# A change to a kernel

A Trainium2 kernel in raw Bass. Each change is traced through the code before it is run; then its result is given, and at the end why.

## The inputs

From the reference program:

~~~python
kernel_name = 'mk_rec_standalone_d1_rec_r8_8570af'
_drawn_inputs = setup_inputs
def setup_inputs(seed: int=0):
    np.random.seed(seed)
    _w = jnp.asarray
    def _rec_inputs():
        import jax
        import jax.numpy as jnp
        _rk = jax.random.key(seed)
        r_x = -0.000611745 + 1.00059 * jax.random.normal(jax.random.fold_in(_rk, 1), (512, 39, 32), jnp.float32)
        return r_x
    r_x = _rec_inputs()
    def _L0_rec_setup():
        import jax, jax.numpy as jnp
        import numpy as np
        LAYER_SIZE = [200, 200, 200]
        SPLIT_HALF = True
        key = jax.random.key(seed)
        ks = jax.random.split(key, 8)
        B, F0, D = (256, 39, 32)
        field_nums = [F0]
        for i, s in enumerate(LAYER_SIZE):
            field_nums.append(s // 2 if SPLIT_HALF and i != len(LAYER_SIZE) - 1 else s)
        inp = {'x': jax.random.normal(ks[0], (B, F0, D), dtype=jnp.float32)}
        for i, s in enumerate(LAYER_SIZE):
            fan_in = field_nums[i] * F0
            scale = float(np.sqrt(6.0 / (fan_in + s)))
            inp[f'W{i}'] = jax.random.uniform(ks[1 + i], (fan_in, s), dtype=jnp.float32, minval=-scale, maxval=scale)
            inp[f'b{i}'] = jnp.zeros((s,), dtype=jnp.float32)
        return inp
    _L0_rec_all = _L0_rec_setup()
    _L0_rec_in = {k: v for k, v in _L0_rec_all.items() if k in ('W0', 'W1', 'W2', 'b0', 'b1', 'b2')}
    del _L0_rec_all
    return {'r_x': r_x, 'L0_rec_W0': _L0_rec_in['W0'], 'L0_rec_W1': _L0_rec_in['W1'], 'L0_rec_W2': _L0_rec_in['W2'], 'L0_rec_b0': _L0_rec_in['b0'], 'L0_rec_b1': _L0_rec_in['b1'], 'L0_rec_b2': _L0_rec_in['b2']}
def setup_inputs(seed=0):
    import zlib
    import numpy as np
    out = dict(_drawn_inputs(seed))
    spreads = {'L0_rec_b0': (0.0, 0.1), 'L0_rec_b1': (0.0, 0.1), 'L0_rec_b2': (0.0, 0.1)}
    factors = {}
    for name, (base, spread) in spreads.items():
        noise = np.random.default_rng([zlib.crc32(name.encode()), seed]).standard_normal(out[name].shape)
        drawn = base * np.exp(spread * noise) if base else spread * noise
        out[name] = jnp.asarray(drawn.astype(out[name].dtype))
    for name, factor in factors.items():
        out[name] = (out[name] * factor).astype(out[name].dtype)
    return out
~~~

## The kernel

This version passes the check below. Parts that the changes do not touch are left out, as marked.

~~~python
from contextlib import ExitStack
import concourse.bass as bass
from concourse import mybir
F32 = mybir.dt.float32
F32R = mybir.dt.float32r
ALU = mybir.AluOpType
ACT = mybir.ActivationFunctionType
P = 128
B, F, D = 512, 39, 32
O = 200
HID = 100
T = P
TILES = B // P
UNITS = TILES * D
SHIFTS = 3
L0_ONES = SHIFTS * F
L0_ROWS = L0_ONES + 1
L0_PAIRS = (F + 1) // 2
L0_CHUNKS = -(-L0_PAIRS // SHIFTS)
XROWS = F + SHIFTS * L0_CHUNKS - 1
NEAR = 13
REST = F - NEAR
WRAP = 20
Q = 4
BLOCKS = 10
FIELDS = Q * BLOCKS
WRAP_BLOCKS = 5
X_BANKS = 3
X_PER_BANK = 4
X_STORES = 2 * Q
MAIN = 96
TAIL = HID - MAIN
CHUNKS = 31
GROUP = 8
GROUPS = 4
TAIL_M = 7
TAIL_CHUNKS = -(-F // TAIL_M)
TAIL_ROWS = TAIL_M * TAIL
ONES_ROW = MAIN + TAIL_ROWS
TAIL_AT = GROUP * (GROUPS - 1)
WHOLE = 1
RING, LOW_RING = 3, 4
PERIOD = 2 * GROUPS + 1
NEW = 64
OUT_COLS = 4 * HID
PLACES = {0: (0, 1), 1: (1, 2), 2: (2, 4)}
HEAD, LOOP_END, LOOP = 5, D - 3, 4
def group_chunks(g):
    return min(GROUP, CHUNKS - GROUP * g)
def split_from(layer, g):
    return WHOLE if (layer, g) == (2, 0) else 0
def split_chunks(layer, g):
    return group_chunks(g) - split_from(layer, g)
def first(n):
    if isinstance(n, int):
        if n == 0:
            return 2
        return PERIOD * n - 2 - max(0, n - (UNITS - 2))
    return PERIOD * n - 2
def ended(n):
    return n + 3
def layers_ended(r, d):
    return (1, 2) if r == TILES - 1 and d >= D - 2 else (0, 2)
def cin_kernel(nc, r_x, W0, W1, W2, b0, b1, b2, out):
    x, w0 = r_x.tensor, W0.tensor
    xt = nc.dram_tensor("x_by_unit", [UNITS, XROWS, T], F32)
    w0c = nc.dram_tensor("w0_columns_again", [REST, REST + WRAP, O], F32)
    w0r = nc.dram_tensor("w0_rows_again", [REST + WRAP, REST, O], F32)
    xt_t, w0c_t, w0r_t = xt.ap().tensor, w0c.ap().tensor, w0r.ap().tensor
    with ExitStack() as ctx:
        def sb(name, shape, dt=F32):
            return ctx.enter_context(nc.sbuf_tensor(name, shape, dt))
        def banks(name, n):
            return ctx.enter_context(nc.psum_tensor(name, [P, n, 512], F32))
        def sem(name):
            return ctx.enter_context(nc.semaphore(name))
        w_split = {0: sb("w_split0", [P, L0_CHUNKS, 2 * O], F32R),
                   1: sb("w_split1", [P, CHUNKS, 2 * O], F32R),
                   2: sb("w_split2", [P, CHUNKS - WHOLE, 2 * O], F32R)}
        w_whole = sb("w_whole", [P, WHOLE, O])
        xb = [sb(f"xb{i}", [P, CHUNKS, T]) for i in range(2)]
        x_left = sb("x_left", [P, T])
        x_right = sb("x_right", [P, L0_CHUNKS, T])
        STAGED = GROUP * O
        HID2_AT, HID1_AT, HID_END = 0, 2 * STAGED, 2 * STAGED + 2 * GROUPS * T
        mixed = sb("mixed", [P, HID_END])
        hid = {2: mixed[:, HID2_AT:HID2_AT + 2 * GROUPS * T].rearrange("p (i g t) -> p i g t", i=2, t=T),
               1: mixed[:, HID1_AT:HID_END].rearrange("p (i g t) -> p i g t", i=2, t=T)}
        z_both = sb("z", [P, WHOLE * T + RING * GROUP * T])
        z_whole = z_both[:, 0:WHOLE * T]
        z = z_both[:, WHOLE * T:].rearrange("p (r e) -> p r e", r=RING)
        z_high = [sb(f"z_high{i}", [P, GROUP * T], F32R) for i in range(RING)]
        z_low = [sb(f"z_low{i}", [P, GROUP * T], F32R) for i in range(LOW_RING)]
        s = sb("s", [P, 4, 2, P])
        half = sb("half", [P, 2, 2, HID])
        half2 = half[:, 0, :, :]
        ident = s[:, 2, 0, :]
        direct = sb("direct", [P, 4, HID])
        fresh_direct = sb("fresh_direct", [P, 4, HID])
        acc = banks("acc", 3)
        turned = banks("turned", 1)
        x_turned = banks("x_turned", X_BANKS)
# ... lines 103 to 112 left out
        w_in = [sem(f"w_in{g}") for g in range(2 * GROUPS)]
        W_COUNT = [32] * (GROUPS - 1) + [16 * (3 + TAIL)]
# ... lines 115 to 120 left out
        pair_sum = sem("pair_sum")
        w_high_done = sem("w_high_done")
        w_low_done = sem("w_low_done")
        w_whole_in = sem("w_whole_in")
        whole_used = sem("whole_used")
        product = sem("product")
        high = sem("high")
        low = sem("low")
        freed = sem("freed")
        half_in, half2_in = sem("half_in"), sem("half2_in")
        s_in, s2_in = sem("s_in"), sem("s2_in")
        tail_dup = sem("tail_dup")
        turned_in = sem("turned_in")
        hid_in = {l: sem(f"hid{l}_in") for l in (1, 2)}
        relu_in = sem("relu_in")
        direct_in, direct_new, direct_begun = sem("direct_in"), sem("direct_new"), sem("direct_begun")
        o_out = [sem(f"o_out{l}") for l in range(3)]
        block = ctx.enter_context(nc.Block())
        def stage(l, g):
            at, n = g % 2 * STAGED, split_chunks(l, g)
            return mixed[:, at:at + n * O].rearrange("p (c o) -> p c o", o=O)
        z_all = z_both
        pair_w, pair_w2 = (z_all[:, i * L0_CHUNKS * O:(i + 1) * L0_CHUNKS * O].rearrange("p (c o) -> p c o", o=O) for i in range(2))
        def x_tile(r):
            at = HID_END - FIELDS * D if r == 0 else HID2_AT + 2 * GROUPS * T
            return mixed[:, at:at + FIELDS * D]
        def xts(r):
            return x_tile(r).rearrange("p (k t) -> p k t", t=T)
        HALVES = 2
        DVE_FIRST, DVE_END = HALVES * Q, HALVES * Q + 5
        def repeat(number):
            u, h, q = number // (HALVES * Q), number // Q % HALVES, number % Q
            n = len(range(4 * Q * h + q, min(CHUNKS, 4 * Q * (h + 1)), Q))
            return u, h, q, n, x_turned[0:MAIN, number % X_BANKS, :]
        def repeat_copy(number):
            u, h, q, n, came = repeat(number)
            at = 4 * Q * h + q
            return xb[u][0:MAIN, at:at + Q * (n - 1) + 1:Q, :], came[:, 0:n * T].rearrange("p (k t) -> p k t", t=T)
        def wait_repeat(queue, number):
            if DVE_FIRST <= number < DVE_END:
                queue.wait_ge(repeats_dve, number - DVE_FIRST + 1)
            else:
                queue.wait_ge(repeats_act, number + 1 - (DVE_END - DVE_FIRST if number >= DVE_END else 0))
        def xb_count(u):
            return 16 * (u + 1) if isinstance(u, int) and u < 2 else 32 * u
        def piece(l, g):
            at = GROUP * g + split_from(l, g) - (WHOLE if l == 2 else 0)
            return w_split[l][:, at:at + split_chunks(l, g), :]
        def load_w(queue, l, g, w, bias):
            k = GROUPS * (l - 1) + g
            skip, n = split_from(l, g), split_chunks(l, g)
            a = GROUP * g + skip
            wt, row = w.tensor, HID * O
            st = stage(l, g)
            if skip:
                queue.dma_start(w_whole[0:MAIN, :, :], bass.AP(wt, 0, [[O, MAIN], [row, skip], [1, O]])).then_inc(w_whole_in, 16)
                queue.dma_start(w_whole[MAIN:P, :, :], bass.AP(wt, CHUNKS * row, [[O, P - MAIN], [row, skip], [1, O]])).then_inc(w_whole_in, 16)
            queue.dma_start(st[0:MAIN, :, :], bass.AP(wt, a * row, [[O, MAIN], [row, n], [1, O]])).then_inc(w_in[k], 16)
            if g < GROUPS - 1:
                queue.dma_start(st[MAIN:P, :, :],
                                bass.AP(wt, (CHUNKS + skip) * row + 32 * g * O, [[O, P - MAIN], [row, n], [1, O]])).then_inc(w_in[k], 16)
            else:
                queue.wait_ge(stage_ready, l)
                full = F // TAIL_CHUNKS
                at = MAIN + TAIL * full
                for t in range(TAIL):
                    queue.dma_start(st[MAIN + t:at:TAIL, 0:TAIL_CHUNKS, :],
                                    bass.AP(wt, (MAIN + t) * O, [[TAIL_CHUNKS * row, full], [row, TAIL_CHUNKS], [1, O]])).then_inc(w_in[k], 16)
                queue.dma_start(st[at:at + TAIL, 0:F - TAIL_CHUNKS * full, :],
                                bass.AP(wt, TAIL_CHUNKS * full * row + MAIN * O, [[O, TAIL], [row, F - TAIL_CHUNKS * full], [1, O]]))\
                     .then_inc(w_in[k], 16)
                queue.dma_start(st[ONES_ROW:ONES_ROW + 1, 0, :], bass.AP(bias.tensor, 0, [[O, 1], [1, O]])).then_inc(w_in[k], 16)
        @block.sync
        def _(sp):
            def load_x(r):
                at = r * (P * F * D)
                tile = x_tile(r)
                sp.dma_start(tile[:, 0:F * D], bass.AP(x, at, [[F * D, P], [1, F * D]])).then_inc(x_in, 16)
                sp.dma_start(tile[:, F * D:FIELDS * D], bass.AP(x, at, [[F * D, P], [1, D]])).then_inc(x_in, 16)
# ... lines 200 to 208 left out
            def load_pairs(u):
                for k in range(SHIFTS):
                    at = slice(k * F, (k + 1) * F)
                    sp.dma_start(x_left[at, :], bass.AP(xt_t, u * (XROWS * T), [[T, F], [1, T]])).then_inc(pairs_in, 16)
                    sp.dma_start(x_right[at, :, :],
                                 bass.AP(xt_t, u * (XROWS * T) + k * T, [[T, F], [SHIFTS * T, L0_CHUNKS], [1, T]]))\
                      .then_inc(pairs_in, 16)
            def load_xb(u, par, g):
                n = group_chunks(g)
                sp.dma_start(xb[par][0:MAIN, GROUP * g:GROUP * g + n, :].rearrange("p c t -> p (c t)"),
                             bass.AP(xt_t, u * (XROWS * T) + GROUP * g * T, [[0, MAIN], [1, n * T]])).then_inc(xb_in[g], 16)
                load_xb_rest(u, par, g)
# ... lines 221 to 289 left out
            def send(l, r, n):
                a, b = PLACES[l]
                if n < UNITS:
                    sp.wait_ge(direct_in, 16 * n - 16)
                else:
                    sp.wait_ge(direct_begun, n - UNITS + 4)
                sp.dma_start(bass.AP(out.tensor, r * (P * OUT_COLS) + a * HID, [[OUT_COLS, P], [1, (b - a) * HID]]),
                             direct[:, a:b, :].rearrange("p h o -> p (h o)")).then_inc(o_out[l], 16)
            def period(r, d, n):
                at = first(n)
                layer0 = layers_ended(r, d)[0] == 0
                at2 = at + GROUPS + (1 if layer0 else 0)
                if d == D - 1:
                    send(0, r, n - 1)
                if d == 1 and r > 0:
                    send(1, r - 1, n - 1)
                if d == 2 and r > 0:
                    send(2, r - 1, n - 1)
                if d == 2 and r < TILES - 1:
                    if r == 0:
                        sp.wait_ge(w_low_done, 1 + 2 * GROUPS)
                    load_x(r + 1)
                if not (r == TILES - 1 and d >= D - 3):
                    sp.wait_ge(product, at + GROUPS + 1)
                    load_pairs(n + 3)
                for g in range(GROUPS):
                    if not (r == TILES - 1 and d == D - 1):
                        sp.wait_ge(product, at2 + g + 1)
                        load_xb(n + 1, 1 - d % 2, g)
                if d == HEAD - 1 and r < TILES - 1:
                    store_x(r + 1)
                    sp.wait_ge(xt_done, 16 * X_STORES * (r + 2))
# ... lines 322 to 334 left out
        def _(pool):
            pool.sem_inc(freed, RING)
            nc.gpsimd.memset(ident, 0.0).then_inc(consts_step, 1)
            nc.gpsimd.memset(s[:, 0:2, 0, HID + TAIL_ROWS - TAIL:P], 1.0).then_inc(consts, 1)
            pool.wait_ge(consts_step, 1)
            nc.gpsimd.affine_select(out=ident, in_=ident, compare_op=ALU.not_equal, fill=1.0,
                                    base=0, pattern=[[-1, P]], channel_multiplier=1).then_inc(consts, 1)
            for l in range(1, 3):
                pool.wait_ge(w_low_done, 4 * l - 1)
                nc.gpsimd.memset(stage(l, GROUPS - 1)[MAIN:P, :, :], 0.0).then_inc(stage_ready, 1)
            def add(a, b):
                return pool.dma_start(direct[:, a:b, :].rearrange("p l o -> p (l o)"), fresh_direct[:, a:b, :].rearrange("p l o -> p (l o)"),
                                      accum_op=ALU.add)
            def fresh(l, r):
                a, b = PLACES[l]
                if r > 0:
                    pool.wait_ge(o_out[l], 16 * r)
                pool.dma_start(direct[:, a:b, :].rearrange("p l o -> p (l o)"), fresh_direct[:, a:b, :].rearrange("p l o -> p (l o)"))\
                    .then_inc(direct_new, 16)
            def period(r, d, n):
                pool.wait_ge(relu_in, n - 1)
                if n == 2:
                    pool.wait_ge(direct_begun, 3)
                else:
                    pool.wait_ge(direct_in, 16 * n - 32)
                if d == D - 1:
                    if r < TILES - 1:
                        fresh(0, r + 1)
                    add(1, 4).then_inc(direct_in, 16)
                elif d == 0:
                    if r > 0:
                        pool.wait_ge(direct_new, NEW * (r - 1) + 32)
                    add(0, 4).then_inc(direct_in, 16)
                elif d == 1:
                    add(0, 1).then_inc(direct_new, 16)
                    fresh(1, r)
                    add(2, 4).then_inc(direct_in, 16)
                elif d == 2:
                    if r > 0:
                        pool.wait_ge(direct_new, NEW * r)
                    fresh(2, r)
                    add(0, 2).then_inc(direct_in, 16)
                else:
                    if d == 3:
                        pool.wait_ge(direct_new, NEW * r + 16)
                    add(0, 4).then_inc(direct_in, 16)
            for n in range(2, UNITS):
                period(n // D, n % D, n)
        @block.vector
        def _(dve):
            def low_w(i, w, st):
                dve.wait_ge(w_high_done, i + 1)
                nc.vector.tensor_tensor(w[:, :, O:2 * O], st, w[:, :, 0:O].bitcast(F32), ALU.subtract).then_inc(w_low_done, 1)
            def low_piece(i, l, g):
                low_w(i, piece(l, g), stage(l, g))
            def ones(i):
                nc.vector.memset(xb[i][MAIN:P, TAIL_AT:CHUNKS, :], 1.0).then_inc(ones_set, 1)
            def slot_read(number):
                if not isinstance(number, int) or number >= RING:
                    dve.wait_ge(low, number - RING + 1)
            def product0(u, number, slot):
                slot_read(number)
                dve.wait_ge(pairs_in, 96 * (u + 1))
                left = x_left[0:L0_ROWS, :].unsqueeze(1).to_broadcast([L0_ROWS, L0_CHUNKS, T])
                dst = z[0:L0_ROWS, slot % RING, 0:L0_CHUNKS * T].rearrange("p (c t) -> p c t", t=T)
                nc.vector.tensor_tensor(dst, left, x_right[0:L0_ROWS, :, :], ALU.mult).then_inc(product, 1)
            def product12(layer, u, par, g, number, slot):
                slot_read(number)
                if g == 0:
                    dve.wait_ge(hid_in[layer], u + 1)
                if layer == 1:
                    dve.wait_ge(xb_in[g], xb_count(u))
                    if isinstance(u, int) and u == 0 and g == 0:
                        wait_repeat(dve, HALVES * Q - 1)
                    if isinstance(u, int) and u == 1 and g == 0:
                        wait_repeat(dve, DVE_END - 1)
                        wait_repeat(dve, 2 * HALVES * Q - 1)
                n, c0 = group_chunks(g), GROUP * g
                dst = z[:, slot % RING, 0:n * T].rearrange("p (c t) -> p c t", t=T)
                left = hid[layer][:, par, g, :].unsqueeze(1).to_broadcast([P, n, T])
                if split_from(layer, g):
                    if not (isinstance(u, int) and u == 0):
                        dve.wait_ge(whole_used, u)
                    dst = z_both[:, 0:n * T].rearrange("p (c t) -> p c t", t=T)
                    if slot % RING:
                        nc.vector.tensor_tensor(dst[:, 0:WHOLE, :], left[:, 0:WHOLE, :], xb[par][:, 0:WHOLE, :], ALU.mult)
                        n, c0 = n - WHOLE, WHOLE
                        dst = z[:, slot % RING, 0:n * T].rearrange("p (c t) -> p c t", t=T)
                        left = left[:, WHOLE:, :]
                nc.vector.tensor_tensor(dst, left, xb[par][:, c0:c0 + n, :], ALU.mult).then_inc(product, 1)
            def lows(number, slot, rows, n):
                dve.wait_ge(high, number + 1)
                if not isinstance(number, int) or number >= LOW_RING:
                    dve.wait_ge(freed, number + 1 - (LOW_RING - RING))
                nc.vector.tensor_tensor(z_low[slot % LOW_RING][0:rows, 0:n * T], z[0:rows, slot % RING, 0:n * T],
                                        z_high[slot % RING][0:rows, 0:n * T].bitcast(F32), ALU.subtract).then_inc(low, 1)
            def sums(a, b, step, added):
                dve.wait_ge(half_in, step)
                if isinstance(added, int) and added < 4:
                    dve.wait_ge(direct_begun, added)
                elif added is not None:
                    dve.wait_ge(relu_in, added - 3)
                nc.vector.tensor_tensor(s[:, a:b, :, 0:HID], acc[:, a:b, 0:O].rearrange("p l (h o) -> p l h o", o=HID),
                                        half[:, a:b, :, :], ALU.add).then_inc(s_in, 1)
            def sums2(u):
                dve.wait_ge(half2_in, u + 1)
                if isinstance(u, int) and u == 0:
                    dve.wait_ge(direct_begun, 3)
                else:
                    dve.wait_ge(relu_in, min(u, UNITS - 2) if isinstance(u, int) else u)
                nc.vector.tensor_tensor(s[:, 2:4, 1, 0:HID], acc[:, 2, 0:O].rearrange("p (h o) -> p h o", o=HID),
                                        half2, ALU.add).then_inc(s2_in, 1)
            def fresh(a, b):
                return nc.vector.tensor_scalar(direct[:, a:b, :], s[:, a:b, 1, 0:HID], 0.0, None, ALU.max)
            def add(a, b):
                return nc.vector.scalar_tensor_tensor(direct[:, a:b, :], s[:, a:b, 1, 0:HID], 0.0, direct[:, a:b, :], ALU.max, ALU.add)
            nc.vector.memset(pair_w, 0.0).then_inc(cleared, 1)
            nc.vector.memset(pair_w2, 0.0).then_inc(cleared, 1)
            nc.vector.memset(x_left[MAIN:P, :], 1.0).then_inc(ones_l0, 1)
            nc.vector.memset(x_right[MAIN:P, :, :], 1.0).then_inc(ones_l0, 1)
            ones(0)
            ones(1)
            for number in range(DVE_FIRST, DVE_END):
                to, came = repeat_copy(number)
                dve.wait_ge(repeated, number + 1)
                nc.vector.tensor_copy(to, came).then_inc(repeats_dve, 1)
            dve.wait_ge(pairs_w_in, 16 * 13)
            nc.vector.tensor_tensor(pair_w[0:L0_ROWS, :, :], pair_w[0:L0_ROWS, :, :], pair_w2[0:L0_ROWS, :, :], ALU.add)\
# ... lines 463 to 508 left out
            dve.wait_ge(s_in, ended(0))
            dve.wait_ge(direct_begun, 2)
            add(0, 1)
            fresh(1, 2).then_inc(direct_begun, 1)
            lows(at + 5, at + 5, P, split_chunks(2, 0))
            product12(2, 0, 0, 2, at + 7, at + 7)
            lows(at + 6, at + 6, P, group_chunks(1))
            product12(2, 0, 0, 3, at + 8, at + 8)
# ... lines 517 to 519 left out
            def period(r, d, n, base, sl):
                par = d % 2
                final = (r, d) == (TILES - 1, D - 1)
                a, b = layers_ended(r, d)
                def slot(p):
                    return sl + p
                product12(1, n, par, 0, base, slot(0))
                lows(base - 1, slot(-1), P, group_chunks(3))
                product12(1, n, par, 1, base + 1, slot(1))
                lows(base, slot(0), P, group_chunks(0))
                product12(1, n, par, 2, base + 2, slot(2))
                lows(base + 1, slot(1), P, group_chunks(1))
                product12(1, n, par, 3, base + 3, slot(3))
                lows(base + 2, slot(2), P, group_chunks(2))
                sums2(n - 2)
                q = 4
                if a == 0:
                    product0(n + 2, base + 4, slot(4))
                if a == 0:
                    lows(base + 3, slot(3), P, group_chunks(3))
                    q = 5
                product12(2, n - 1, 1 - par, 0, base + q, slot(q))
                if a == 0:
                    lows(base + 4, slot(4), L0_ROWS, L0_CHUNKS)
                else:
                    lows(base + 3, slot(3), P, group_chunks(3))
                product12(2, n - 1, 1 - par, 1, base + q + 1, slot(q + 1))
                lows(base + q, slot(q), P, split_chunks(2, 0))
                product12(2, n - 1, 1 - par, 2, base + q + 2, slot(q + 2))
                if final:
                    sums(a, b, ended(n), n + 2)
                lows(base + q + 1, slot(q + 1), P, group_chunks(1))
                product12(2, n - 1, 1 - par, 3, base + q + 3, slot(q + 3))
                lows(base + q + 2, slot(q + 2), P, group_chunks(2))
                if not final:
                    sums(a, b, ended(n), n + 2)
# ... lines 556 to 565 left out
            at = first(UNITS)
            lows(at - 1, at - 1, P, group_chunks(3))
            product12(2, UNITS - 1, 1, 0, at, at)
            sums2(UNITS - 2)
            for g in range(1, GROUPS):
                product12(2, UNITS - 1, 1, g, at + g, at + g)
                lows(at + g - 1, at + g - 1, P, split_chunks(2, g - 1))
            lows(at + 3, at + 3, P, group_chunks(3))
            dve.wait_ge(s_in, ended(UNITS - 1))
            dve.wait_ge(s2_in, UNITS - 1)
            dve.wait_ge(direct_in, 16 * (UNITS - 2))
            add(1, 4).then_inc(direct_begun, 1)
            dve.wait_ge(direct_begun, 4)
            sums2(UNITS - 1)
            dve.wait_ge(s2_in, UNITS)
            add(2, 4).then_inc(direct_begun, 1)
        @block.scalar
        def _(act):
            def highs(number, slot, rows, n):
                act.wait_ge(freed, number + 1)
                act.wait_ge(product, number + 1)
                nc.scalar.activation(z_high[slot % RING][0:rows, 0:n * T], z[0:rows, slot % RING, 0:n * T], ACT.Copy).then_inc(high, 1)
            def second_half(a, b, last):
                act.wait_ge(freed, RING + last + 1)
                nc.scalar.activation(half[:, a:b, :, :], acc[:, a:b, O:2 * O].rearrange("p l (h o) -> p l h o", o=HID), ACT.Copy)\
                  .then_inc(half_in, 1)
            def second_half2(last):
                act.wait_ge(freed, RING + last + 1)
                nc.scalar.activation(half2, acc[:, 2, O:2 * O].rearrange("p (h o) -> p h o", o=HID), ACT.Copy)\
                  .then_inc(half2_in, 1)
            def dup(a, b, step):
                act.wait_ge(s_in, step)
                nc.scalar.activation(s[:, a:b, 0, HID:HID + TAIL_ROWS - TAIL].rearrange("p l (j q) -> p l j q", q=TAIL),
                                     s[:, a:b, 0, MAIN:HID].unsqueeze(2).to_broadcast([P, b - a, TAIL_M - 1, TAIL]), ACT.Copy).then_inc(tail_dup, 1)
            def hidden(l, u, par, step):
                h, t = hid[l + 1][:, par, :, :], turned[:, 0, l * P:(l + 1) * P]
                act.wait_ge(turned_in, step)
                nc.scalar.activation(h[0:MAIN, :, :], t[0:MAIN, :].unsqueeze(1).to_broadcast([MAIN, GROUPS, T]), ACT.Relu)
                nc.scalar.activation(h[MAIN:P, GROUPS - 1, :], t[MAIN:P, :], ACT.Relu)
                for g in range(GROUPS - 1):
                    last = nc.scalar.activation(h[MAIN:P, g, :], t[32 * g:32 * (g + 1), :], ACT.Relu)
                last.then_inc(hid_in[l + 1], 1)
            def relu_direct(r, d, n):
                a = 1 if (r, d) == (TILES - 1, D - 1) else 0
                act.wait_ge(s_in, ended(n - 1))
                act.wait_ge(s2_in, n - 1)
                if not (isinstance(n, int) and n == 2):
                    act.wait_ge(direct_in, 16 * n - 32)
                if d in (0, 2) and r > 0:
                    act.wait_ge(direct_new, NEW * (r - 1) + 32 if d == 0 else NEW * r)
                if d == 3:
                    act.wait_ge(direct_new, NEW * r + 16)
                nc.scalar.activation(fresh_direct[:, a:4, :], s[:, a:4, 1, 0:HID], ACT.Relu).then_inc(relu_in, 1)
            def turned_x(r, bank):
                n = min(X_PER_BANK, BLOCKS - X_PER_BANK * bank)
                act.wait_ge(x_turned_in, X_BANKS * (r + 1))
                nc.scalar.activation(xts(r)[:, X_PER_BANK * bank:X_PER_BANK * bank + n, :],
                                     x_turned[:, bank, 0:n * T].rearrange("p (k t) -> p k t", t=T), ACT.Copy).then_inc(xts_in, 1)
            def high_w(w, st):
                nc.scalar.activation(w[:, :, 0:O], st, ACT.Copy).then_inc(w_high_done, 1)
            def high_piece(l, g):
                act.wait_ge(w_in[GROUPS * (l - 1) + g], W_COUNT[g])
                high_w(piece(l, g), stage(l, g))
            for bank in range(X_BANKS):
                turned_x(0, bank)
            def repeated_x(a, b):
                for number in range(a, b):
                    to, came = repeat_copy(number)
                    act.wait_ge(repeated, number + 1)
                    nc.scalar.activation(to, came, ACT.Copy).then_inc(repeats_act, 1)
# ... lines 636 to 669 left out
            highs(at + 4, at + 4, L0_ROWS, L0_CHUNKS)
            act.wait_ge(w_low_done, 8)
            hidden(1, 0, 0, ended(0))
            hidden(0, 2, 0, ended(0))
            highs(at + 5, at + 5, P, split_chunks(2, 0))
            highs(at + 6, at + 6, P, group_chunks(1))
            second_half(0, 2, at + 4)
            highs(at + 7, at + 7, P, group_chunks(2))
# ... lines 678 to 680 left out
            def period(r, d, n, base, sl):
                par = d % 2
                final = (r, d) == (TILES - 1, D - 1)
                turn = d == HEAD - 1 and r < TILES - 1
                a, b = layers_ended(r, d)
                def slot(p):
                    return sl + p
                highs(base, slot(0), P, group_chunks(0))
                highs(base + 1, slot(1), P, group_chunks(1))
                highs(base + 2, slot(2), P, group_chunks(2))
                second_half2(base - 1)
                hidden(1, n - 1, 1 - par, ended(n - 1))
                highs(base + 3, slot(3), P, group_chunks(3))
                q = 4
                if a == 0:
                    highs(base + 4, slot(4), L0_ROWS, L0_CHUNKS)
                    q = 5
                if not final:
                    hidden(0, n + 1, 1 - par, ended(n - 1))
                relu_direct(r, d, n)
                highs(base + q, slot(q), P, split_chunks(2, 0))
                if turn:
                    for bank in range(X_BANKS):
                        turned_x(r + 1, bank)
                highs(base + q + 1, slot(q + 1), P, group_chunks(1))
                if final:
                    second_half(a, b, base + q - 1)
                highs(base + q + 2, slot(q + 2), P, group_chunks(2))
                if final:
                    dup(a, b, ended(n))
                else:
                    second_half(a, b, base + q - 1)
                highs(base + q + 3, slot(q + 3), P, group_chunks(3))
                if not final:
                    dup(a, b, ended(n))
# ... lines 716 to 724 left out
                    period(r, d, n, first(n), first(n))
            at = first(UNITS)
            hidden(1, UNITS - 1, 1, ended(UNITS - 1))
            second_half2(at - 1)
            for g in range(GROUPS):
                highs(at + g, at + g, P, split_chunks(2, g))
            act.wait_ge(s2_in, UNITS - 1)
            second_half2(at + 3)
        @block.tensor
        def _(pe):
            def multiply(layer, number, slot, g=0):
                c0, n = (0, L0_CHUNKS) if layer == 0 else (GROUP * g + split_from(layer, g), split_chunks(layer, g))
                rows, chunks = (L0_ROWS, L0_CHUNKS) if layer == 0 else (P, CHUNKS)
                a = acc[:, layer, :]
                if split_from(layer, g):
                    pe.wait_ge(product, number + 1)
                    for c in range(WHOLE):
                        used = nc.tensor.matmul(a[:, 0:O], z_whole[:, c * T:(c + 1) * T], w_whole[:, c, :], start=(c == 0), stop=False,
                                                skip_group_check=True)
                    used.then_inc(whole_used, 1)
                pe.wait_ge(low, number + 1)
                for c in range(c0, c0 + n):
                    tok = slice((c - c0) * T, (c - c0 + 1) * T)
                    w = w_split[layer][0:rows, c - (WHOLE if layer == 2 else 0), :]
                    nc.tensor.matmul(a[:, 0:2 * O], z_high[slot % RING][0:rows, tok], w, start=(c == 0), stop=False, skip_group_check=True)
                    last = nc.tensor.matmul(a[:, 0:O], z_low[slot % LOW_RING][0:rows, tok], w[:, 0:O], start=False, stop=(c == chunks - 1),
                                            skip_group_check=True)
                last.then_inc(freed, 1)
            def transpose(a, b, step):
                pe.wait_ge(tail_dup, step)
                if a == 0 and not (isinstance(step, int) and step < 2):
                    pe.wait_ge(hid_in[1], step - 1)
                if b == 2 and not (isinstance(step, int) and step < 4):
                    pe.wait_ge(hid_in[2], step - 3)
                for l in range(a, b):
                    last = nc.tensor.transpose(turned[:, 0, l * P:(l + 1) * P], s[:, l, 0, :], ident)
                last.then_inc(turned_in, 1)
            def turn_x(r):
                pe.wait_ge(x_in, 32 * (r + 1))
                if r > 0:
                    pe.wait_ge(xts_in, X_BANKS * r)
                for k in range(BLOCKS):
                    bank, j = k // X_PER_BANK, k % X_PER_BANK
                    t = nc.tensor.transpose(x_turned[:, bank, j * T:(j + 1) * T], x_tile(r)[:, k * P:(k + 1) * P], ident)
                    if j == X_PER_BANK - 1 or k == BLOCKS - 1:
                        t.then_inc(x_turned_in, 1)
# ... lines 771 to 786 left out
            for g in range(GROUPS):
                pe.wait_ge(w_low_done, 2 + g)
                multiply(1, at + g, at + g, g)
                if g == 1:
                    transpose(0, 1, 2)
            multiply(0, at + GROUPS, at + GROUPS)
            at = first(1)
            pe.wait_ge(s_in, ended(0))
            multiply(1, at, at, 0)
            multiply(1, at + 1, at + 1, 1)
            transpose(0, 2, ended(0))
            multiply(1, at + 2, at + 2, 2)
            multiply(1, at + 3, at + 3, 3)
            multiply(0, at + 4, at + 4)
            pe.wait_ge(w_whole_in, 32)
            for g in range(GROUPS):
                pe.wait_ge(w_low_done, 2 + GROUPS + g)
                multiply(2, at + 5 + g, at + 5 + g, g)
            transpose(0, 2, ended(1))
            def period(r, d, n, base, sl):
                final = (r, d) == (TILES - 1, D - 1)
                a, b = layers_ended(r, d)
                def slot(p):
                    return sl + p
                pe.wait_ge(s_in, ended(n - 1))
                multiply(1, base, slot(0), 0)
                multiply(1, base + 1, slot(1), 1)
                if d == HEAD - 1 and r < TILES - 1:
                    turn_x(r + 1)
                multiply(1, base + 2, slot(2), 2)
                multiply(1, base + 3, slot(3), 3)
                q = 4
                if a == 0:
                    multiply(0, base + 4, slot(4))
                    q = 5
                pe.wait_ge(s2_in, n - 1)
                for g in range(GROUPS):
                    if final and g == 2:
                        transpose(a, b, ended(n))
                    multiply(2, base + q + g, slot(q + g), g)
                if not final:
                    transpose(a, b, ended(n))
# ... lines 829 to 836 left out
                    n = r * D + d
                    period(r, d, n, first(n), first(n))
            at = first(UNITS)
            pe.wait_ge(s2_in, UNITS - 1)
            for g in range(GROUPS):
                multiply(2, at + g, at + g, g)
_INS = ["r_x", "L0_rec_W0", "L0_rec_W1", "L0_rec_W2", "L0_rec_b0", "L0_rec_b1", "L0_rec_b2"]
_OUTS = [((B, OUT_COLS), "float32")]
def kernel(**inputs):
# ... lines 846 to 851 left out
    for name in _INS:
        a = _np.ascontiguousarray(inputs[name])
        arrays[f"in_{name}_dram"] = a
        args.append(nc.dram_tensor(f"in_{name}_dram", a.shape, _mybir.dt.from_np(a.dtype), kind="ExternalInput").ap())
    for i, (shape, dtype) in enumerate(_OUTS):
        dt = _mybir.dt.from_np(_np.dtype(dtype))
        args.append(nc.dram_tensor(f"out_{i}_dram", shape, dt, kind="ExternalOutput").ap())
# ... lines 859 to 862 left out
~~~

## The check

Each version is built for the chip and then run in the instruction-level simulator with its race detector on. The run must end, and the outputs must be finite and agree with the reference within bounds. A version can fail by a data race, a semaphore race, a deadlock, NaN or inf, wrong values, a read of memory that it has not written, or a refusal by the build. The simulator fills memory that was never written with NaN and refuses most reads of bytes that still belong to an earlier tile. The race detector takes semaphore waits and drains, with what follows from them, as order. Queue order serves between TensorE's matmuls and transposes, except in the row-tile case below; on another engine it does not order a compute instruction's write after an earlier compute instruction's read, whatever the distance. It also counts as data races, when nothing orders them, two engines on one PSUM bank and 32-partition quadrant, reads included; two matmuls from different row tiles of one tiling mode into one bank and quadrant; and two Pool instructions in which different Q7 cores both read or both write the same 16 partitions, the cores being counted from each operand's start partition. A wait on an engine's compute instruction covers its earlier compute instructions. Most reads of SBUF or PSUM bytes last written under another tensor's name are refused, padding included.

## Change 1, to the kernel above

~~~diff
--- before.py
+++ after.py
@@ -38,7 +38,6 @@
 TAIL_ROWS = TAIL_M * TAIL
 ONES_ROW = MAIN + TAIL_ROWS
 TAIL_AT = GROUP * (GROUPS - 1)
-WHOLE = 1
 RING, LOW_RING = 3, 4
 PERIOD = 2 * GROUPS + 1
 NEW = 64
@@ -47,10 +46,6 @@
 HEAD, LOOP_END, LOOP = 5, D - 3, 4
 def group_chunks(g):
     return min(GROUP, CHUNKS - GROUP * g)
-def split_from(layer, g):
-    return WHOLE if (layer, g) == (2, 0) else 0
-def split_chunks(layer, g):
-    return group_chunks(g) - split_from(layer, g)
 def first(n):
     if isinstance(n, int):
         if n == 0:
@@ -76,8 +71,7 @@
             return ctx.enter_context(nc.semaphore(name))
         w_split = {0: sb("w_split0", [P, L0_CHUNKS, 2 * O], F32R),
                    1: sb("w_split1", [P, CHUNKS, 2 * O], F32R),
-                   2: sb("w_split2", [P, CHUNKS - WHOLE, 2 * O], F32R)}
-        w_whole = sb("w_whole", [P, WHOLE, O])
+                   2: sb("w_split2", [P, CHUNKS, 2 * O], F32R)}
         xb = [sb(f"xb{i}", [P, CHUNKS, T]) for i in range(2)]
         x_left = sb("x_left", [P, T])
         x_right = sb("x_right", [P, L0_CHUNKS, T])
@@ -86,9 +80,8 @@
         mixed = sb("mixed", [P, HID_END])
         hid = {2: mixed[:, HID2_AT:HID2_AT + 2 * GROUPS * T].rearrange("p (i g t) -> p i g t", i=2, t=T),
                1: mixed[:, HID1_AT:HID_END].rearrange("p (i g t) -> p i g t", i=2, t=T)}
-        z_both = sb("z", [P, WHOLE * T + RING * GROUP * T])
-        z_whole = z_both[:, 0:WHOLE * T]
-        z = z_both[:, WHOLE * T:].rearrange("p (r e) -> p r e", r=RING)
+        z_all = sb("z", [P, RING * GROUP * T])
+        z = z_all.rearrange("p (r e) -> p r e", r=RING)
         z_high = [sb(f"z_high{i}", [P, GROUP * T], F32R) for i in range(RING)]
         z_low = [sb(f"z_low{i}", [P, GROUP * T], F32R) for i in range(LOW_RING)]
         s = sb("s", [P, 4, 2, P])
@@ -96,7 +89,6 @@
         half2 = half[:, 0, :, :]
         ident = s[:, 2, 0, :]
         direct = sb("direct", [P, 4, HID])
-        fresh_direct = sb("fresh_direct", [P, 4, HID])
         acc = banks("acc", 3)
         turned = banks("turned", 1)
         x_turned = banks("x_turned", X_BANKS)
@@ -121,8 +113,6 @@
         pair_sum = sem("pair_sum")
         w_high_done = sem("w_high_done")
         w_low_done = sem("w_low_done")
-        w_whole_in = sem("w_whole_in")
-        whole_used = sem("whole_used")
         product = sem("product")
         high = sem("high")
         low = sem("low")
@@ -137,9 +127,8 @@
         o_out = [sem(f"o_out{l}") for l in range(3)]
         block = ctx.enter_context(nc.Block())
         def stage(l, g):
-            at, n = g % 2 * STAGED, split_chunks(l, g)
+            at, n = g % 2 * STAGED, group_chunks(g)
             return mixed[:, at:at + n * O].rearrange("p (c o) -> p c o", o=O)
-        z_all = z_both
         pair_w, pair_w2 = (z_all[:, i * L0_CHUNKS * O:(i + 1) * L0_CHUNKS * O].rearrange("p (c o) -> p c o", o=O) for i in range(2))
         def x_tile(r):
             at = HID_END - FIELDS * D if r == 0 else HID2_AT + 2 * GROUPS * T
@@ -164,21 +153,16 @@
         def xb_count(u):
             return 16 * (u + 1) if isinstance(u, int) and u < 2 else 32 * u
         def piece(l, g):
-            at = GROUP * g + split_from(l, g) - (WHOLE if l == 2 else 0)
-            return w_split[l][:, at:at + split_chunks(l, g), :]
+            return w_split[l][:, GROUP * g:GROUP * g + group_chunks(g), :]
         def load_w(queue, l, g, w, bias):
             k = GROUPS * (l - 1) + g
-            skip, n = split_from(l, g), split_chunks(l, g)
-            a = GROUP * g + skip
+            n, a = group_chunks(g), GROUP * g
             wt, row = w.tensor, HID * O
             st = stage(l, g)
-            if skip:
-                queue.dma_start(w_whole[0:MAIN, :, :], bass.AP(wt, 0, [[O, MAIN], [row, skip], [1, O]])).then_inc(w_whole_in, 16)
-                queue.dma_start(w_whole[MAIN:P, :, :], bass.AP(wt, CHUNKS * row, [[O, P - MAIN], [row, skip], [1, O]])).then_inc(w_whole_in, 16)
             queue.dma_start(st[0:MAIN, :, :], bass.AP(wt, a * row, [[O, MAIN], [row, n], [1, O]])).then_inc(w_in[k], 16)
             if g < GROUPS - 1:
                 queue.dma_start(st[MAIN:P, :, :],
-                                bass.AP(wt, (CHUNKS + skip) * row + 32 * g * O, [[O, P - MAIN], [row, n], [1, O]])).then_inc(w_in[k], 16)
+                                bass.AP(wt, CHUNKS * row + 32 * g * O, [[O, P - MAIN], [row, n], [1, O]])).then_inc(w_in[k], 16)
             else:
                 queue.wait_ge(stage_ready, l)
                 full = F // TAIL_CHUNKS
@@ -343,15 +327,19 @@
                 pool.wait_ge(w_low_done, 4 * l - 1)
                 nc.gpsimd.memset(stage(l, GROUPS - 1)[MAIN:P, :, :], 0.0).then_inc(stage_ready, 1)
             def add(a, b):
-                return pool.dma_start(direct[:, a:b, :].rearrange("p l o -> p (l o)"), fresh_direct[:, a:b, :].rearrange("p l o -> p (l o)"),
+                return pool.dma_start(direct[:, a:b, :], s[:, a:b, 1, 0:HID],
                                       accum_op=ALU.add)
             def fresh(l, r):
                 a, b = PLACES[l]
                 if r > 0:
                     pool.wait_ge(o_out[l], 16 * r)
-                pool.dma_start(direct[:, a:b, :].rearrange("p l o -> p (l o)"), fresh_direct[:, a:b, :].rearrange("p l o -> p (l o)"))\
+                pool.dma_start(direct[:, a:b, :], s[:, a:b, 1, 0:HID])\
                     .then_inc(direct_new, 16)
+            def sum2(u):
+                pool.wait_ge(half2_in, u + 1)
+                pool.dma_start(s[:, 2:4, 1, 0:HID], half2, accum_op=ALU.add).then_inc(s2_in, 16)
             def period(r, d, n):
+                sum2(n - 2)
                 pool.wait_ge(relu_in, n - 1)
                 if n == 2:
                     pool.wait_ge(direct_begun, 3)
@@ -380,6 +368,8 @@
                     add(0, 4).then_inc(direct_in, 16)
             for n in range(2, UNITS):
                 period(n // D, n % D, n)
+            sum2(UNITS - 2)
+            sum2(UNITS - 1)
         @block.vector
         def _(dve):
             def low_w(i, w, st):
@@ -412,15 +402,6 @@
                 n, c0 = group_chunks(g), GROUP * g
                 dst = z[:, slot % RING, 0:n * T].rearrange("p (c t) -> p c t", t=T)
                 left = hid[layer][:, par, g, :].unsqueeze(1).to_broadcast([P, n, T])
-                if split_from(layer, g):
-                    if not (isinstance(u, int) and u == 0):
-                        dve.wait_ge(whole_used, u)
-                    dst = z_both[:, 0:n * T].rearrange("p (c t) -> p c t", t=T)
-                    if slot % RING:
-                        nc.vector.tensor_tensor(dst[:, 0:WHOLE, :], left[:, 0:WHOLE, :], xb[par][:, 0:WHOLE, :], ALU.mult)
-                        n, c0 = n - WHOLE, WHOLE
-                        dst = z[:, slot % RING, 0:n * T].rearrange("p (c t) -> p c t", t=T)
-                        left = left[:, WHOLE:, :]
                 nc.vector.tensor_tensor(dst, left, xb[par][:, c0:c0 + n, :], ALU.mult).then_inc(product, 1)
             def lows(number, slot, rows, n):
                 dve.wait_ge(high, number + 1)
@@ -433,17 +414,9 @@
                 if isinstance(added, int) and added < 4:
                     dve.wait_ge(direct_begun, added)
                 elif added is not None:
-                    dve.wait_ge(relu_in, added - 3)
+                    dve.wait_ge(direct_in, 16 * (added - 3))
                 nc.vector.tensor_tensor(s[:, a:b, :, 0:HID], acc[:, a:b, 0:O].rearrange("p l (h o) -> p l h o", o=HID),
                                         half[:, a:b, :, :], ALU.add).then_inc(s_in, 1)
-            def sums2(u):
-                dve.wait_ge(half2_in, u + 1)
-                if isinstance(u, int) and u == 0:
-                    dve.wait_ge(direct_begun, 3)
-                else:
-                    dve.wait_ge(relu_in, min(u, UNITS - 2) if isinstance(u, int) else u)
-                nc.vector.tensor_tensor(s[:, 2:4, 1, 0:HID], acc[:, 2, 0:O].rearrange("p (h o) -> p h o", o=HID),
-                                        half2, ALU.add).then_inc(s2_in, 1)
             def fresh(a, b):
                 return nc.vector.tensor_scalar(direct[:, a:b, :], s[:, a:b, 1, 0:HID], 0.0, None, ALU.max)
             def add(a, b):
@@ -510,7 +483,7 @@
             dve.wait_ge(direct_begun, 2)
             add(0, 1)
             fresh(1, 2).then_inc(direct_begun, 1)
-            lows(at + 5, at + 5, P, split_chunks(2, 0))
+            lows(at + 5, at + 5, P, group_chunks(0))
             product12(2, 0, 0, 2, at + 7, at + 7)
             lows(at + 6, at + 6, P, group_chunks(1))
             product12(2, 0, 0, 3, at + 8, at + 8)
@@ -531,7 +504,6 @@
                 lows(base + 1, slot(1), P, group_chunks(1))
                 product12(1, n, par, 3, base + 3, slot(3))
                 lows(base + 2, slot(2), P, group_chunks(2))
-                sums2(n - 2)
                 q = 4
                 if a == 0:
                     product0(n + 2, base + 4, slot(4))
@@ -544,7 +516,7 @@
                 else:
                     lows(base + 3, slot(3), P, group_chunks(3))
                 product12(2, n - 1, 1 - par, 1, base + q + 1, slot(q + 1))
-                lows(base + q, slot(q), P, split_chunks(2, 0))
+                lows(base + q, slot(q), P, group_chunks(0))
                 product12(2, n - 1, 1 - par, 2, base + q + 2, slot(q + 2))
                 if final:
                     sums(a, b, ended(n), n + 2)
@@ -566,18 +538,16 @@
             at = first(UNITS)
             lows(at - 1, at - 1, P, group_chunks(3))
             product12(2, UNITS - 1, 1, 0, at, at)
-            sums2(UNITS - 2)
             for g in range(1, GROUPS):
                 product12(2, UNITS - 1, 1, g, at + g, at + g)
-                lows(at + g - 1, at + g - 1, P, split_chunks(2, g - 1))
+                lows(at + g - 1, at + g - 1, P, group_chunks(g - 1))
             lows(at + 3, at + 3, P, group_chunks(3))
             dve.wait_ge(s_in, ended(UNITS - 1))
-            dve.wait_ge(s2_in, UNITS - 1)
+            dve.wait_ge(s2_in, 16 * (UNITS - 1))
             dve.wait_ge(direct_in, 16 * (UNITS - 2))
             add(1, 4).then_inc(direct_begun, 1)
             dve.wait_ge(direct_begun, 4)
-            sums2(UNITS - 1)
-            dve.wait_ge(s2_in, UNITS)
+            dve.wait_ge(s2_in, 16 * UNITS)
             add(2, 4).then_inc(direct_begun, 1)
         @block.scalar
         def _(act):
@@ -589,8 +559,11 @@
                 act.wait_ge(freed, RING + last + 1)
                 nc.scalar.activation(half[:, a:b, :, :], acc[:, a:b, O:2 * O].rearrange("p l (h o) -> p l h o", o=HID), ACT.Copy)\
                   .then_inc(half_in, 1)
-            def second_half2(last):
+            def halves2(u, last):
                 act.wait_ge(freed, RING + last + 1)
+                if not (isinstance(u, int) and u == 0):
+                    act.wait_ge(direct_in, 16 * u)
+                nc.scalar.activation(s[:, 2:4, 1, 0:HID], acc[:, 2, 0:O].rearrange("p (h o) -> p h o", o=HID), ACT.Copy)
                 nc.scalar.activation(half2, acc[:, 2, O:2 * O].rearrange("p (h o) -> p h o", o=HID), ACT.Copy)\
                   .then_inc(half2_in, 1)
             def dup(a, b, step):
@@ -608,14 +581,14 @@
             def relu_direct(r, d, n):
                 a = 1 if (r, d) == (TILES - 1, D - 1) else 0
                 act.wait_ge(s_in, ended(n - 1))
-                act.wait_ge(s2_in, n - 1)
+                act.wait_ge(s2_in, 16 * n - 16)
                 if not (isinstance(n, int) and n == 2):
                     act.wait_ge(direct_in, 16 * n - 32)
                 if d in (0, 2) and r > 0:
                     act.wait_ge(direct_new, NEW * (r - 1) + 32 if d == 0 else NEW * r)
                 if d == 3:
                     act.wait_ge(direct_new, NEW * r + 16)
-                nc.scalar.activation(fresh_direct[:, a:4, :], s[:, a:4, 1, 0:HID], ACT.Relu).then_inc(relu_in, 1)
+                nc.scalar.activation(s[:, a:4, 1, 0:HID], s[:, a:4, 1, 0:HID], ACT.Relu).then_inc(relu_in, 1)
             def turned_x(r, bank):
                 n = min(X_PER_BANK, BLOCKS - X_PER_BANK * bank)
                 act.wait_ge(x_turned_in, X_BANKS * (r + 1))
@@ -671,7 +644,7 @@
             act.wait_ge(w_low_done, 8)
             hidden(1, 0, 0, ended(0))
             hidden(0, 2, 0, ended(0))
-            highs(at + 5, at + 5, P, split_chunks(2, 0))
+            highs(at + 5, at + 5, P, group_chunks(0))
             highs(at + 6, at + 6, P, group_chunks(1))
             second_half(0, 2, at + 4)
             highs(at + 7, at + 7, P, group_chunks(2))
@@ -688,7 +661,7 @@
                 highs(base, slot(0), P, group_chunks(0))
                 highs(base + 1, slot(1), P, group_chunks(1))
                 highs(base + 2, slot(2), P, group_chunks(2))
-                second_half2(base - 1)
+                halves2(n - 2, base - 1)
                 hidden(1, n - 1, 1 - par, ended(n - 1))
                 highs(base + 3, slot(3), P, group_chunks(3))
                 q = 4
@@ -698,7 +671,7 @@
                 if not final:
                     hidden(0, n + 1, 1 - par, ended(n - 1))
                 relu_direct(r, d, n)
-                highs(base + q, slot(q), P, split_chunks(2, 0))
+                highs(base + q, slot(q), P, group_chunks(0))
                 if turn:
                     for bank in range(X_BANKS):
                         turned_x(r + 1, bank)
@@ -725,27 +698,22 @@
                     period(r, d, n, first(n), first(n))
             at = first(UNITS)
             hidden(1, UNITS - 1, 1, ended(UNITS - 1))
-            second_half2(at - 1)
+            halves2(UNITS - 2, at - 1)
             for g in range(GROUPS):
-                highs(at + g, at + g, P, split_chunks(2, g))
-            act.wait_ge(s2_in, UNITS - 1)
-            second_half2(at + 3)
+                highs(at + g, at + g, P, group_chunks(g))
+            act.wait_ge(s2_in, 16 * (UNITS - 1))
+            act.wait_ge(direct_begun, 4)
+            halves2(UNITS - 1, at + 3)
         @block.tensor
         def _(pe):
             def multiply(layer, number, slot, g=0):
-                c0, n = (0, L0_CHUNKS) if layer == 0 else (GROUP * g + split_from(layer, g), split_chunks(layer, g))
+                c0, n = (0, L0_CHUNKS) if layer == 0 else (GROUP * g, group_chunks(g))
                 rows, chunks = (L0_ROWS, L0_CHUNKS) if layer == 0 else (P, CHUNKS)
                 a = acc[:, layer, :]
-                if split_from(layer, g):
-                    pe.wait_ge(product, number + 1)
-                    for c in range(WHOLE):
-                        used = nc.tensor.matmul(a[:, 0:O], z_whole[:, c * T:(c + 1) * T], w_whole[:, c, :], start=(c == 0), stop=False,
-                                                skip_group_check=True)
-                    used.then_inc(whole_used, 1)
                 pe.wait_ge(low, number + 1)
                 for c in range(c0, c0 + n):
                     tok = slice((c - c0) * T, (c - c0 + 1) * T)
-                    w = w_split[layer][0:rows, c - (WHOLE if layer == 2 else 0), :]
+                    w = w_split[layer][0:rows, c, :]
                     nc.tensor.matmul(a[:, 0:2 * O], z_high[slot % RING][0:rows, tok], w, start=(c == 0), stop=False, skip_group_check=True)
                     last = nc.tensor.matmul(a[:, 0:O], z_low[slot % LOW_RING][0:rows, tok], w[:, 0:O], start=False, stop=(c == chunks - 1),
                                             skip_group_check=True)
@@ -798,7 +766,6 @@
             multiply(1, at + 2, at + 2, 2)
             multiply(1, at + 3, at + 3, 3)
             multiply(0, at + 4, at + 4)
-            pe.wait_ge(w_whole_in, 32)
             for g in range(GROUPS):
                 pe.wait_ge(w_low_done, 2 + GROUPS + g)
                 multiply(2, at + 5 + g, at + 5 + g, g)
@@ -819,7 +786,7 @@
                 if a == 0:
                     multiply(0, base + 4, slot(4))
                     q = 5
-                pe.wait_ge(s2_in, n - 1)
+                pe.wait_ge(half2_in, n - 1)
                 for g in range(GROUPS):
                     if final and g == 2:
                         transpose(a, b, ended(n))
@@ -837,7 +804,7 @@
                     n = r * D + d
                     period(r, d, n, first(n), first(n))
             at = first(UNITS)
-            pe.wait_ge(s2_in, UNITS - 1)
+            pe.wait_ge(half2_in, UNITS - 1)
             for g in range(GROUPS):
                 multiply(2, at + g, at + g, g)
 _INS = ["r_x", "L0_rec_W0", "L0_rec_W1", "L0_rec_W2", "L0_rec_b0", "L0_rec_b1", "L0_rec_b2"]
~~~

### Trace

1. The hunks in order.
 - `WHOLE`, `split_from` and `split_chunks` go; `w_split[2]` gets 31 chunks and `w_whole` goes.
 - `z` loses its 128 leading columns; `z_all` is now the tensor itself.
 - `fresh_direct`, `w_whole_in` and `whole_used` go.
 - `stage`, `piece` and `load_w` use `group_chunks`.
 - Pool's `add` and `fresh` read `s[:, a:b, 1, 0:HID]`. The new `sum2` accumulates `half2` into `s[:, 2:4, 1, 0:HID]` by DMA, `s2_in` += 16.
 - DVE loses `sums2` and the whole-chunk product; `sums` waits on `direct_in`.
 - ACT: `halves2` copies both halves of `acc[:, 2]`, one into `s`, one into `half2`; `relu_direct` works in place in `s`.
 - PE: the whole-chunk matmuls go, and layer 2 waits on `half2_in`.

2. Space. `w_split2` grows by 1600 bytes a partition. `w_whole` gives back 800, `fresh_direct` 1600 and `z` 512, so the total falls by 1312 bytes. The two pair buffers take 2*7*200 = 2800 columns of `z_all`, which has 3*8*128 = 3072. They fit.

3. Layer 2 group 0 weights. `stage(2, 0)` now holds 8*200 = 1600 columns, exactly `STAGED`. Rows MAIN..127 come from `CHUNKS * row + 32 * g * O`, with 32 rows, as groups 1 and 2 do. `piece(2, 0)` covers chunks 0..7, and `multiply` indexes `c` directly. For c=0 the high matmul has `start=True` over all 400 columns, so no earlier whole matmul is needed. `hid[2]` overlays the stage, and ACT still has `act.wait_ge(w_low_done, 8)` before `hidden(1, 0, 0, ...)`. This is consistent.

4. Products. `z[:, slot % RING]` is rewritten after `low` for number-3. That low subtraction itself follows `high`, so both readers are finished. PE no longer reads `z`, so dropping `whole_used` opens nothing.

5. The `acc[:, 2]` bank. `halves2(n - 2, base - 1)` waits `freed` at RING + base, which covers the last layer 2 matmul of the previous unit. Both ACT reads precede `half2_in`, whose wait covers the earlier instruction. PE waits `half2_in` at n-1 before overwriting the bank. No other engine touches it now. Closed.

6. Is `half2` overwritten before the DMA reads it? `second_half(0, 2, ...)` writes `half[:, 0]` in the same period n. Before it ACT runs `relu_direct`, with `act.wait_ge(s2_in, 16 * n - 16)`. `sum2(0..n-2)` gives 16(n-1) = 16n-16, so that DMA is done. In the other direction, `halves2` in the next period follows `dup`, which waited `s_in` for the DVE read. Closed.

7. Liveness. Period 2: ACT finishes `halves2(0)`, Pool's `sum2(0)` brings `s2_in` to 16, relu raises `relu_in` to 1, Pool issues and `direct_in` reaches 16. DVE's `sums` with added=4 waits for 16*(4-3) = 16. Middle, n=33 (r=1, d=1): `fresh(1, 1)` waits `o_out[1]` at 16. SP sends that first in its own period 33 once `direct_in` reaches 16*32-16 = 496, which Pool's period 32 supplies. Last: the loop issues `sum2(0..125)`, then 126 and 127. `direct_in` ends at 16*126, matching `halves2(126)` and the final DVE wait. `direct_begun` 4 precedes `halves2(127)`. No cycle appears in these trips.

8. Who still reads `s[:, 2:4, 1]` when `halves2` overwrites it? In an ordinary period Pool issues `add(0, 4).then_inc(direct_in, 16)`, and the next `halves2(u)` waits `direct_in` at 16*u, which is that very increment. The ordinary case closes.

9. Period n=2 is r=0, d=2. Pool issues `fresh(2, r)`, a DMA reading `s[:, 2:4, 1, 0:HID]` with `then_inc(direct_new, 16)`, and then `add(0, 2).then_inc(direct_in, 16)`, which reads only places 0 and 1. In period 3 ACT runs `halves2(1, ...)`, waits `freed` and `direct_in` >= 16, and writes `s[:, 2:4, 1, 0:HID]`. Does anything it waits on follow from `direct_new` >= 16? ACT's wait `if d == 3: act.wait_ge(direct_new, NEW * r + 16)` sits in `relu_direct`, later in the same period. Pool's wait for 16 comes in its d==3 branch, after `sum2(1)`. SP, DVE and PE have no printed wait on `direct_new`. So the DMA read and the ACT write are joined by no semaphore.

10. Can the later `add(0, 2)` stand for the earlier DMA? The Trainium skill's DMA page says the ordering a kernel author has is the completion semaphore, and that sharing a queue or engine is not a substitute. It does say that within one queue of one SDMA engine a later descriptor's completion means earlier ones have finished reading. That softens the hardware risk, yet the check orders by semaphore waits and drains. Formerly `fresh_direct` was first rewritten in `relu_direct`, after the `direct_new` wait. Using `s` as the DMA source moves the first overwrite ahead of it.

11. The same form occurs elsewhere. At d=31, `fresh(0, r + 1)` reads `s[:, 0:1, 1]` under `direct_new`, while `add(1, 4)` carries `direct_in`. DVE's `sums(0, 2, ...)` of that period waits `half_in` and `direct_in` at 16*(n-1), not `direct_new`, and writes `s[:, 0:2, :, 0:HID]`. At d=1, r>0, `add(0, 1)` and `fresh(1, r)` read places 0 and 1 under `direct_new`, while `direct_in` comes from `add(2, 4)`; `sums` overwrites both. ACT's waits for 32 or NEW*r come only in the following period's relu. Three sites share the missing edge.

12. In-place relu. It waits `s_in` and `s2_in`, and its input and output are the same elements. Pool waits `relu_in`. The final relu from place 1 leaves place 0 to nobody. Nothing further turns up.

13. Weighing. Arithmetic, space, PSUM and progress hold. The earliest fault is at n=3: ACT's write of `s[:, 2:4, 1]` against the `fresh(2, 0)` DMA read, with the `direct_new` wait placed too late. The forecast is a data race report, with the remaining doubt being whether the detector lets a later Pool DMA's completion cover earlier DMA reads.

Verdict before the run: it fails with a data race (chance of passing: 27 in 100).

### Result

The version deadlocked.

~~~text
DeadlockException: Deadlock detected!
simulate(): machine quiescent with 8 timeline(s) still parked — deadlock:
  The program has branches, so an instruction said to be still to come may never run.
  Core 0: ACT is stuck at I-8803 (Activation, kernel.py:566): direct_in (Sem145) is 2016 and must be >= 2032. Everything found on this core that adds to it has run; PL I-2522 (DMACopy, kernel.py:330) is the last in program order.
  Core 0: PL is stuck at I-2526 (DMACopy, kernel.py:340): half2_in (Sem137) is 127 and must be >= 128. ACT I-8804 (Activation, kernel.py:567) would add 1, but comes 1 instruction after I-8803, where ACT is stuck.
  Core 0: SP is stuck at I-1844 (DMACopy, kernel.py:280): direct_begun (Sem147) is 4 and must be >= 5. DVE I-5770 (TensorScalarPtr, kernel.py:423) would add 1, but DVE is stuck at it.
  Core 0: PE is stuck at I-16681 (EventSemaphore, just after kernel.py:718): barrier_Pool_Activation_PE_DVE_SP_release (Sem97) is 0 and must be >= 1. PL I-16688 (EventSemaphore) would add 4, but comes 4 instructions after I-2526, where PL is stuck.
  Core 0: DVE is stuck at I-5770 (TensorScalarPtr, kernel.py:423): s2_in (Sem139) is 2032 and must be >= 2048. PL I-2526 (DMACopy, kernel.py:340) would add 16, but PL is stuck at it.
~~~

## Trying a fix

ACT stops in `halves2(UNITS - 1, at + 3)`: `act.wait_ge(direct_in, 16 * u)` with u = 127 asks 2032. Pool adds 16 once per period for n = 2 to 127, 126 times, so `direct_in` ends at 2016. ACT therefore never raises `half2_in` to 128, Pool's `sum2(127)` cannot bring `s2_in` from 2032 to 2048, DVE cannot make its last add, and SP waits for `direct_begun` 5. PE is only at the closing barrier. The change's wait in `halves2` set this off. Unit 127 needs DVE's `add(1, 4)` finished before `s` is overwritten; `direct_begun` 4, awaited just before the call, supplies that, after DVE itself saw 2016. So the repair exempts the last unit from the impossible wait. `halves2(126)` asks exactly 2016 and stays.

~~~diff
--- before.py
+++ after.py
@@ -562,5 +562,5 @@
             def halves2(u, last):
                 act.wait_ge(freed, RING + last + 1)
-                if not (isinstance(u, int) and u == 0):
+                if not (isinstance(u, int) and u in (0, UNITS - 1)):
                     act.wait_ge(direct_in, 16 * u)
                 nc.scalar.activation(s[:, 2:4, 1, 0:HID], acc[:, 2, 0:O].rearrange("p (h o) -> p h o", o=HID), ACT.Copy)
~~~

ACT passes on `direct_begun` 4, writes both halves, and `half2_in` 128 releases `sum2(127)`; `s2_in` 2048 and `direct_begun` 5 follow. The earlier `s2_in` wait protects `half2`. The remaining risk is steps 9 to 11: a later Pool DMA's `direct_in` stands for earlier DMA reads. Their packets likely share rings, where a later write follows earlier reads, and the run reached the tail without a race report, so passing is likely. Chance of passing: 83 in 100.

The patched version passed the check.

The run confirms the impossible wait as the deadlock's cause: with unit 127 exempted, every engine finishes and the outputs agree. The patch cures the fault and gives up no part of the change; `direct_begun` 4 carries the needed order. It does not show by itself why the sites of steps 9 to 11 are accepted; the forecast's shared rings remain likely. The patched version was not run on a chip.

## Why change 1 failed

A wait above the sum of all increments never passes. The code decides this, and a chip would hang as well, since the missing increment is nowhere in it.

In the tail DVE makes the add that would have been Pool's next period and signals it on `direct_begun`. Before the change `sums2` allowed for this: its wait on `relu_in` was capped by `min(u, UNITS - 2)`. `halves2` took over the index without a cap.

The trace in hindsight. Step 7 failed. It put `direct_in` at 16*126, "matching `halves2(126)`", then passed `halves2(127)` with "`direct_begun` 4 precedes". It treated the explicit `direct_begun` wait as enough and did not put u = 127 into the helper's own wait. Step 13's claim that progress holds repeats this error.

Steps 9 to 11 and 13 forecast a race that the check does not report: the patched version keeps all three sites. Each source read is followed on Pool's queue by the DMA whose `direct_in` increment the overwriting engine awaits. In the first, `add(0, 2)` follows `fresh(2, r)`, and `halves2(1)` waits for its 16. Within one ring a later packet's write, the semaphore's included, comes after an earlier packet's read. The order holds where the later DMA increments from every ring that the earlier one reads on. Step 10 cited the rule for reads and set it aside. That it is what satisfied the checker is likely; no message says so.

To carry over. When a helper used in both loop and tail gains a wait that scales with its index, put the tail's last index into it and compare with the total of all increments, especially where another engine does the tail's step under another semaphore.
